# A change to a kernel

A Trainium2 kernel in raw Bass. Each change is traced through the code before it is run; then its result is given, and at the end why.

## The inputs

The reference program's inputs, by name, type and shape:

~~~text
x: float32 [3125, 16]
src: int32 [103125]
dst: int32 [103125]
edge_attr_16: float32 [103125, 16]
edge_attr_6: float32 [103125, 6]
edge_type_8: int32 [103125]
L0_gnn_W1: float32 [16, 48]
L0_gnn_b1: float32 [48]
L0_gnn_W2: float32 [48, 32]
L0_gnn_b2: float32 [32]
L0_gnn_Wfc: float32 [32, 16]
L0_gnn_bfc: float32 [16]
L1_gnn_kW1: float32 [6, 128]
L1_gnn_kb1: float32 [128]
L1_gnn_kW2: float32 [128, 128]
L1_gnn_kb2: float32 [128]
L1_gnn_kW3: float32 [128, 256]
L1_gnn_kb3: float32 [256]
L1_gnn_root_W: float32 [4, 16, 16]
L1_gnn_root_b: float32 [4, 16]
L2_gnn_W1: float32 [8, 16, 32]
L2_gnn_root1: float32 [16, 32]
L2_gnn_b1: float32 [32]
L2_gnn_W2: float32 [8, 32, 16]
L2_gnn_root2: float32 [32, 16]
L2_gnn_b2: float32 [16]
L3_gnn_W_msg: float32 [16, 256]
L3_gnn_b_msg: float32 [256]
L3_gnn_W_attn: float32 [16, 256]
L3_gnn_b_attn: float32 [256]
~~~

## The kernel

This version passes the check below. Parts that the changes do not touch are left out, as marked.

~~~python
from contextlib import ExitStack
import concourse.bass as bass
from concourse import mybir
F32 = mybir.dt.float32
F16 = mybir.dt.float16
BF16 = mybir.dt.bfloat16
I32 = mybir.dt.int32
ALU = mybir.AluOpType
ACT = mybir.ActivationFunctionType
AX_X = mybir.AxisListType.X
P = 128
N, E, LAT = 3125, 103125, 16
NP, NT = 125, 25
COLS = -(-E // P)
CH = 26
NCH = COLS // CH
HALF = NCH // 2
PAIRS = CH // 2
REL = 8
KD = 128
DEPTH = 4
EPS = 1e-5
BIG = 3.0e38
SKIP = 4096
J3 = 13
N3 = COLS // J3
CC = 256
STAGES = [("gcn1", 16, "plain"), ("gcn2", 32, "plain")] + [(f"nnconv{i}", 16, "mlp") for i in range(DEPTH)] \
    + [("rgcn1", 32, "weighted"), ("rgcn2", 16, "weighted")]
NEAR, FAR = 5, 5
BLOCK = NEAR * P
PICK = {"gcn1": (10, 2), "gcn2": (12, 4)}
PICK.update({f"nnconv{i}": (8, 2) for i in range(DEPTH)})
MAXPICK = max(m for m, _ in PICK.values())
assert BLOCK * FAR >= N
assert NP * NT == N and NCH * CH == COLS and N3 * J3 == COLS and NCH % 2 == 1
def over_chunks(eng, body):
    body(0, 0)
    body(1, 1)
    with eng.Fori(1, HALF) as turn:
        body(turn * 2, 0)
        body(turn * 2 + 1, 1)
    body(NCH - 1, 0)
def over_chunks3(eng, body):
    body(0, 0)
    body(1, 1)
    with eng.Fori(1, N3 // 2 - 1) as turn:
        body(turn * 2, 0)
        body(turn * 2 + 1, 1)
    body(N3 - 2, 0)
    body(N3 - 1, 1)
H_RING, W_RING = 3, 4
W_BANKS = (0, 1, 4, 5)
H1_BANKS, H2_BANKS = (2, 3, 6), (4, 5, 7)
def ring(size, s, i):
    while i < 0:
        i, s = i + PAIRS, 1 - s
    return (i + s * (PAIRS % size)) % size
def ago(size, s, i):
    b = 1
    while ring(size, s, i - b) != ring(size, s, i):
        b += 1
    return b
def known(k):
    return isinstance(k, int)
def half(k):
    return k // 2
def build(nc, x, src, srcT, dst, ends, etype, eaT, efT, W1, b1, W2, b2, Wfc, bfc, kW1, kb1, kW2, kb2, kW3, kb3,
          rootW, rootb, RW1, Rroot1, Rb1, RW2, Rroot2, Rb2, Wm, bm, Wa, ba, out, upto=9):
    with ExitStack() as ctx:
        def sb(name, shape, dt=F32):
            return ctx.enter_context(nc.sbuf_tensor(name, shape, dt))
        def sem(name):
            return ctx.enter_context(nc.semaphore(name))
        def dram(name, shape, dt=F32):
            return nc.dram_tensor(name, shape, dt, kind="Internal").ap()
# ... lines 77 to 86 left out
        pick_index = dram("pick_index", [COLS * P], F16)
        h2_dram = dram("h2_dram", [KD, COLS * P])
        rel_index = dram("rel_index", [P, COLS], I32)
        tables = [table16, table32] + [table16] * DEPTH + [rel32, rel16]
# ... lines 91 to 100 left out
        X = sb("X", [NP, NT, 16])
# ... lines 102 to 117 left out
        ARENA = 40700
        pick_mask = sb("pick_mask", [P, COLS, FAR], BF16)
        neg_lanes = sb("neg_lanes", [P, NEAR])
        lanes = sb("lanes", [P, NEAR])
        arena = sb("arena", [P, ARENA])
        at = [0]
        def carve(parts, *shape, dt=F32):
# ... lines 125 to 133 left out
            if dt != F32:
                v = v.bitcast(dt)
                v = v[:, 0:full]
            if len(shape) == 2:
                v = v.rearrange("p (a b) -> p a b", a=shape[0])
            if len(shape) == 3:
                v = v.rearrange("p (a b c) -> p a b c", a=shape[0], b=shape[1])
            return v
# ... lines 142 to 150 left out
        h2s = [carve(KD, CH * P) for _ in range(2)]
# ... lines 152 to 155 left out
        pick_in = [carve(P, MAXPICK * P, dt=F16) for _ in range(2)]
# ... lines 157 to 208 left out
        AFTER_PEAK = at[0]
# ... lines 210 to 229 left out
        ps = ctx.enter_context(nc.psum_tensor("ps", [P, 8, 512], F32))
# ... lines 231 to 236 left out
        paced = sem("paced")
# ... lines 238 to 243 left out
        agg_gathered = sem("agg_gathered")
# ... lines 245 to 255 left out
        h1_ready = sem("h1_ready"); h1_made = sem("h1_made")
# ... lines 257 to 259 left out
        pick_loaded = [sem(f"pick_loaded{s}") for s in range(2)]
        off_made = sem("off_made"); lanes_made = sem("lanes_made")
        hot_made = sem("hot_made"); picked = sem("picked"); masked = sem("masked"); kept_rows = sem("kept_rows")
        h2_stored = [sem(f"h2_stored{s}") for s in range(2)]; h2_loaded = [sem(f"h2_loaded{s}") for s in range(2)]
# ... lines 264 to 284 left out
        DENSE = [(16, [(W1s[:, :], 48, 2)]), (48, [(W2s[:, :], 32, 2)]), (32, [(Wfcs[:, :], 16, 2)])] \
            + [(16, [(rootWs[:, i, :], 16, 7)]) for i in range(DEPTH)] \
            + [(16, [(Rroot1s[:, :], 32, 4)]), (32, [(Rroot2s[:, :], 16, 4)])]
        REL_W = {7: (RW1s[:, :, :].rearrange("p r c -> p (r c)"), 256), 8: (RW2s[:, :, :].rearrange("p r c -> p (r c)"), 128)}
        GROUP = 4
        NG = -(-NT // GROUP)
        def dense_out(bank, width, t):
            per = 512 // width
            return ps[0:NP, bank + t // per, (t % per) * width:(t % per + 1) * width]
        def dense_all(bank, width):
            per = 512 // width
            for t0 in range(0, NT, per):
                n = min(per, NT - t0)
                yield t0, n, ps[0:NP, bank + t0 // per, 0:n * width].rearrange("p (t c) -> p t c", c=width)
        block = ctx.enter_context(nc.Block())
        def span_bank(width):
            return 6
        def gather_base(st):
            cols = sum(CH - PICK.get(STAGES[i][0], (0, 0))[0] for i in range(st))
            return [16 * cols * (HALF + 1), 16 * cols * HALF]
        def pick_groups(st):
            m, groups = PICK[STAGES[st][0]]
            per = m // groups
            return [(g, CH - m + g * per, per, (2 if STAGES[st][2] == "mlp" else 0) + g) for g in range(groups)]
        def groups_before(st):
            return NCH * sum(PICK.get(STAGES[i][0], (0, 0))[1] for i in range(st))
        LOADS = [
            (dsti[:, :], dst), (typei[:, :], etype), (srci[:, :], src), (srcTi[:, :], srcT),
            (firstrow_i[:, :], ends[0:1, :].broadcast_to([P, P])),
            (lastrow_i[:, :], ends[1:2, :].broadcast_to([P, P])),
            (X[:, :, :], x.rearrange("(p t) c -> p t c", t=NT)),
            (W1s[:, :], W1), (W2s[:, :], W2), (Wfcs[:, :], Wfc),
# ... lines 317 to 321 left out
            (Rroot1s[:, :], Rroot1), (Rroot2s[:, :], Rroot2),
            (b1s[:, :], b1.rearrange("(a n) -> a n", a=1).broadcast_to([NP, 48])),
            (b2s[:, :], b2.rearrange("(a n) -> a n", a=1).broadcast_to([NP, 32])),
            (bfcs[:, :], bfc.rearrange("(a n) -> a n", a=1).broadcast_to([NP, 16])),
            (Rb1s[:, :], Rb1.rearrange("(a n) -> a n", a=1).broadcast_to([NP, 32])),
            (Rb2s[:, :], Rb2.rearrange("(a n) -> a n", a=1).broadcast_to([NP, 16])),
            (rootbs[:, :, :].rearrange("p d o -> p (d o)"),
             rootb.rearrange("(a d) o -> a (d o)", a=1).broadcast_to([NP, DEPTH * 16])),
        ]
        TABLE_FROM = [None] * 8
        @block.sync
        def _(sp):
# ... lines 334 to 352 left out
            for st, (name, C, kind) in enumerate(STAGES[:upto]):
# ... lines 354 to 369 left out
                D = CH - m
                if m:
                    sp.wait_ge(table_written, 16 * (st + 1))
                    full = N // P
                    tf = table_f.rearrange("p a b -> p (a b)")[:, 0:FAR * NEAR * C].rearrange("p (b c) -> p b c", c=C)
                    sp.dma_start(tf[:, 0:full, :], tables[st][0:full * P, :].rearrange("(b p) c -> p b c", p=P))\
                        .then_inc(table_back, 16)
                    sp.dma_start(tf[0:N - full * P, full, :], tables[st][full * P:N, :]).then_inc(table_back, 16)
                ib = [16 * (HALF + 1) * st, 16 * HALF * st]
                gb = gather_base(st)
                pick_v = pick_index.rearrange("(a k n) -> a k n", a=1, k=NCH)
                h2_v = h2_dram.rearrange("c (k n) -> c k n", k=NCH)
                def store(k, s):
                    sp.wait_ge(rows_scanned, NCH * st + k + 1)
                    sp.dma_start(sums_v[:, k, :], scanned_rows[s][:, 0:CH * C // 32, :].rearrange("p a b -> p (a b)"))\
                        .then_inc(stored[s], 16)
                def body(k, s):
                    if not isinstance(k, int) or k >= 2:
                        sp.wait_ge(gathered[s], half(k) * (16 * D) + gb[s])
                    elif st:
                        sp.wait_ge(gathered[s], gb[s])
                    sp.dma_start(index[:, s, :], idx_v[:, k, :]).then_inc(index_loaded[s], 16)
                    if m:
                        if not known(k) or st or k >= 2:
                            sp.wait_ge(hot_made, k * NEAR + (NEAR * NCH * st - NEAR))
                    if st == 0 and (not known(k) or k >= 2):
                        sp.wait_ge(h1_ready, k * PAIRS - PAIRS)
                    if kind == "mlp":
                        if not known(k) or k >= 2:
                            sp.wait_ge(w_ready, k * PAIRS + (NCH * PAIRS * (st - 2) - PAIRS))
                        elif st > 2:
                            sp.wait_ge(w_ready, NCH * PAIRS * (st - 2))
                        elif k == 0:
                            sp.wait_ge(h2_stored[0], 16 * (HALF + 1))
                            sp.wait_ge(h2_stored[1], 16 * HALF)
                    if m:
                        sp.dma_start(pick_in[s][:, 0:m * P], pick_v[:, k, D * P:CH * P].broadcast_to([P, m * P]))\
                            .then_inc(pick_loaded[s], 16)
                    if st == 0:
                        sp.dma_start(eaTs[s], ea_v[:, k, :]).then_inc(ea_loaded[s], 16)
                        if not known(k) or k >= 1:
                            store_h2(k - 1, 1 - s)
                    if kind == "mlp":
                        sp.dma_start(h2s[s], h2_v[:, k, :]).then_inc(h2_loaded[s], 16)
                    if not isinstance(k, int) or k >= 2:
                        store(k - 2, s)
                if st:
                    sp.wait_ge(agg_gathered, 16 * NT * st)
                def store_h2(k, s):
                    sp.wait_ge(h2_made, k * PAIRS + PAIRS)
                    sp.dma_start(h2_v[:, k, :], h2s[s]).then_inc(h2_stored[s], 16)
                over_chunks(sp, body)
                if st == 0:
                    store_h2(NCH - 1, 0)
                store(NCH - 2, 1)
                store(NCH - 1, 0)
            sp.wait_ge(table_ready, 9)
            sp.dma_start(table16.rearrange("(p t) c -> p t c", t=NT), X[:, :, :]).then_inc(table_written, 16)
            for half_, (w, b) in enumerate(((Wa, ba), (Wm, bm))):
                sp.dma_start(Wcat[0:16, half_, :], w).then_inc(Wcat_loaded, 16)
                sp.dma_start(Wcat[16:17, half_, :], b.rearrange("(a n) -> a n", a=1)).then_inc(Wcat_loaded, 16)
            sp.wait_ge(zeros_made, 1)
            for t in range(NT):
                sp.dma_start(attn_table[t * NP:(t + 1) * NP, :], zeros).then_inc(zeroed, 16)
            src3 = src.rearrange("p (k u) -> p k u", u=J3)
            end3 = end_index.rearrange("p (k u) -> p k u", u=J3)
            neg3 = neg_flags.rearrange("p (k u) -> p k u", u=J3)
            ef3 = efT.rearrange("c (k n) -> c k n", k=N3)
            def load_end(k, s):
                if not known(k) or k >= 2:
                    sp.wait_ge(scattered, k * (16 * J3) - 16 * J3)
                sp.dma_start(end_of[:, s, :], end3[:, k, :]).then_inc(end_loaded[s], 16)
# ... lines 442 to 462 left out
        def _(pool):
# ... lines 464 to 466 left out
            nc.gpsimd.memset(ident[:, :], 0.0).then_inc(pre_pool, 1)
            pool.wait_ge(pre_pool, 4)
            nc.gpsimd.affine_select(out=ident[:, :], in_=ident[:, :], compare_op=ALU.not_equal, fill=1.0, base=0,
                                    pattern=[[-1, P]], channel_multiplier=1).then_inc(pre_pool, 1)
            pool.wait_ge(rowno_made, 1)
            pool.wait_ge(pre_dma, 16 * 9)
            for t in range(NT + 1):
                if t >= 2:
                    pool.wait_ge(pre_pe2, t - 1)
                nc.gpsimd.indirect_dma_start(edge_rows[t % 2][:, :], None, dst_rows,
                                             bass.IndirectOffsetOnAxis(rowno[:, t:t + 1], 0)).then_inc(pre_gather[t % 2], 16)
            for st, (name, C, kind) in enumerate(STAGES[:upto]):
                ib = [16 * (HALF + 1) * st, 16 * HALF * st]
                pool.wait_ge(table_written, 16 * (st + 1))
                def body(k, s):
                    pool.wait_ge(index_loaded[s], half(k) * 16 + (ib[s] + 16))
                    if kind == "mlp":
                        if not isinstance(k, int) or k >= 2:
                            pool.wait_ge(prod_done, k * PAIRS + (NCH * PAIRS * (st - 2) - PAIRS))
                    elif not isinstance(k, int) or k >= 2:
                        taken = st if st < 2 else st - DEPTH
                        pool.wait_ge(rows_taken, k + (NCH * taken - 1))
                    if not isinstance(k, int):
                        pool.wait_ge(paced, k + (1 + (NCH - 3) * st - 2))
                        nc.gpsimd.tensor_tensor(pace[0:1, 0:1], pace[0:1, 1:2], pace[0:1, 1:2], ALU.add).then_inc(paced, 1)
                    for u in range(CH - PICK.get(name, (0, 0))[0]):
                        r = rows[s].rearrange("p a b -> p (a b)")
                        nc.gpsimd.indirect_dma_start(r[:, u * C:(u + 1) * C], None, tables[st],
                                                     bass.IndirectOffsetOnAxis(index[:, s, u:u + 1], 0))\
                            .then_inc(gathered[s], 16)
                over_chunks(pool, body)
                pool.wait_ge(stored[0], 16 * (HALF + 1) * (st + 1))
                pool.wait_ge(stored[1], 16 * HALF * (st + 1))
                aggf = agg.rearrange("p a b -> p (a b)")
                for t in range(NT):
                    nc.gpsimd.indirect_dma_start(aggf[:, t * C:(t + 1) * C], None, sums16 if C == 16 else sums32,
                                                 bass.IndirectOffsetOnAxis(last_edge[:, t:t + 1], 0)).then_inc(agg_gathered, 16)
            pool.wait_ge(table_written, 16 * 9)
            paced0 = 1 + (NCH - 3) * len(STAGES)
            def gather3(k, s):
                for u in range(J3):
                    nc.gpsimd.indirect_dma_start(xrows[s][:, u * 16:(u + 1) * 16], None, table16,
                                                 bass.IndirectOffsetOnAxis(index[:, s, u:u + 1], 0)).then_inc(x_gathered[s], 16)
            def scatter3(s):
                for u in range(J3):
                    nc.gpsimd.indirect_dma_start(attn_table, bass.IndirectOffsetOnAxis(end_of[:, s, u:u + 1], 0),
                                                 end_rows[:, u, :], None, bounds_check=N - 1, oob_is_err=False)\
                        .then_inc(scattered, 16)
            for k in range(2):
                pool.wait_ge(L3_loaded[k], 48)
                gather3(k, k)
            pool.wait_ge(zeroed, 16 * NT)
            def body3(k, s):
                pool.wait_ge(peaked, k + 1)
                if not known(k) or k >= 1:
                    pool.wait_ge(num_done, k)
                d3, n3, p3 = (a.rearrange("p (c u) -> p c u", u=J3 + 1) for a in (decay, attn_neg, peak))
                nc.gpsimd.tensor_tensor(d3[:, :, 1:J3 + 1], p3[:, :, 0:J3], n3[:, :, 1:J3 + 1], ALU.add).then_inc(decay_begun, 1)
                if not known(k) or k >= 1:
                    pool.wait_ge(end_loaded[1 - s], half(k + 1) * 16)
                    pool.wait_ge(rows_made, k * 3)
                if not known(k) or k + 2 < N3:
                    pool.wait_ge(scored, k * J3 + J3)
                    pool.wait_ge(L3_loaded[s], half(k) * 48 + 96)
                if not known(k):
                    pool.wait_ge(paced, k + (paced0 - 2))
                    nc.gpsimd.tensor_tensor(pace[0:1, 0:1], pace[0:1, 1:2], pace[0:1, 1:2], ALU.add).then_inc(paced, 1)
                if not known(k) or k >= 1:
                    scatter3(1 - s)
                if not known(k) or k + 2 < N3:
                    gather3(k + 2, s)
            over_chunks3(pool, body3)
            pool.wait_ge(end_loaded[1], 16 * (N3 // 2))
            pool.wait_ge(rows_made, 3 * N3)
            scatter3(1)
            pool.wait_ge(scattered, 16 * J3 * N3)
            pool.wait_ge(own_cleared, 1)
            nc.gpsimd.indirect_dma_start(own, None, attn_table, bass.IndirectOffsetOnAxis(fix_index[:, :], 0),
                                         bounds_check=N - 1, oob_is_err=False).then_inc(tail_gather, 16)
            pool.wait_ge(fixed, 1)
            nc.gpsimd.indirect_dma_start(attn_table, bass.IndirectOffsetOnAxis(fix_index[:, :], 0), both, None,
                                         bounds_check=N - 1, oob_is_err=False).then_inc(tail_scatter, 16)
        @block.scalar
        def _(act):
            def dense_copies(d):
                cin = DENSE[d][0]
                for g in range(NG):
                    n = min(GROUP, NT - g * GROUP) * NP
                    act.wait_ge(transposed, NG * d + g + 1)
                    if d and g == 0:
                        act.wait_ge(dense_done, d)
                    nc.scalar.activation(featT[0:cin, g * GROUP * NP:g * GROUP * NP + n], ps[0:cin, g % 2, 0:n],
                                         ACT.Copy).then_inc(featT_ready, 1)
            def sqrt(n):
                act.wait_ge(to_sqrt, n)
                nc.scalar.activation(stat[:, 3, :], stat[:, 2, :], ACT.Sqrt).then_inc(sqrt_done, 1)
            sqrt(1)
            def hots(st, k, s):
                name = STAGES[st][0]
                m, groups = PICK[name]
                gb_ = groups_before(st)
                act.wait_ge(pick_loaded[s], half(k) * 16 + (16 * ((HALF + 1) if s == 0 else HALF) * st + 16))
                act.wait_ge(picked, (k * groups + (gb_ - groups)) if not known(k) or k >= 2 else gb_)
                for near in range(NEAR + 1):
                    if near < NEAR:
                        act.wait_ge(hot_made, k * NEAR + (NEAR * NCH * st + max(near - 1, 0)))
                        nc.scalar.activation(far_off[near % 2][:, 0:m * P], pick_in[s][:, 0:m * P], ACT.Abs,
                                             bias=neg_lanes[:, near:near + 1]).then_inc(off_made, 1)
                    if near:
                        act.wait_ge(off_made, k * NEAR + (NEAR * NCH * (st - 2) + near))
                        nc.scalar.activation(hot[s][:, near - 1, 0:m * P], far_off[(near - 1) % 2][:, 0:m * P], ACT.Relu,
                                             bias=1.0, scale=-1.0).then_inc(hot_made, 1)
            def make_h1(q, s, i):
                slot = ring(H_RING, s, i)
                act.wait_ge(h1_ready, q + 1)
                b = ago(H_RING, s, i)
                if not known(q) or q >= b:
                    act.wait_ge(h2_ready, q + (1 - b))
                nc.scalar.activation(h1s[slot], ps[:, H1_BANKS[slot], 0:2 * P], ACT.Gelu_apprx_tanh, bias=kb1s[:, 0:1])\
                    .then_inc(h1_made, 1)
            def make_h2(q, s, i):
                act.wait_ge(h2_ready, q + 1)
                slot, place = ring(H_RING, s, i), (i % PAIRS) * 2 * P
                nc.scalar.activation(h2s[s if i >= 0 else 1 - s][:, place:place + 2 * P], ps[:, H2_BANKS[slot], 0:2 * P],
                                     ACT.Gelu_apprx_tanh, bias=kb2s[:, 0:1]).then_inc(h2_made, 1)
            def mlp(k, s):
                for i in range(PAIRS):
                    q = k * PAIRS + i
                    make_h1(q, s, i)
                    if not (known(k) and q < 2):
                        make_h2(k * PAIRS + (i - 2), s, i - 2)
                    if i == 1 and (not known(k) or k >= 2):
                        act.wait_ge(h2_stored[s], half(k) * 16)
            over_chunks(act, mlp)
            make_h2(NCH * PAIRS - 2, 0, PAIRS - 2)
            make_h2(NCH * PAIRS - 1, 0, PAIRS - 1)
            dense_copies(0)
            dense_copies(1)
            dense_copies(2)
            sqrt(2)
            for d in range(DEPTH):
                if upto <= 2 + d:
                    return
                dense_copies(3 + d)
                st = 2 + d
                def chunk(k, s):
                    if not known(k) or k + 1 < NCH:
                        hots(st, k + 1, 1 - s)
                    o = scanned_rows[s].rearrange("p a b -> p (a b)")[:, 0:CH * 16].rearrange("p (u c) -> p u c", c=16)
                    so = scan_out.rearrange("p a b -> p (a b)")[:, 0:16 * (CH + 1)].rearrange("p (c u) -> p c u", u=CH + 1)
                    act.wait_ge(scanned, k + (NCH * st + 1))
                    act.wait_ge(stored[s], half(k) * 16 + 16 * ((HALF + 1) if s == 0 else HALF) * st)
                    nc.scalar.activation(o, so[:, :, 1:CH + 1].rearrange("p c u -> p u c"), ACT.Copy).then_inc(rows_scanned, 1)
                act.wait_ge(lanes_made, 1)
                hots(st, 0, 0)
                over_chunks(act, chunk)
                act.wait_ge(to_gelu, d + 1)
                nc.scalar.activation(nodes[:, :, :], tmp[:, :, 0:16], ACT.Gelu_apprx_tanh).then_inc(gelu_done, 1)
            sqrt(3)
            for n, d in enumerate((7, 8)):
                if upto <= 6 + n:
                    return
                dense_copies(d)
                w = REL_W[d][1]
                for t in range(NT):
                    act.wait_ge(y_ready, NT * n + t + 1)
                    nc.scalar.activation(ysb[:, t, 0:w], ps[0:NP, 2 + t % 2, 0:w], ACT.Copy).then_inc(y_taken, 1)
            sqrt(4)
            n3 = attn_neg.rearrange("p (c u) -> p c u", u=J3 + 1)
            p3 = peak.rearrange("p (c u) -> p c u", u=J3 + 1)
            d3 = decay.rearrange("p (c u) -> p c u", u=J3 + 1)
            def make_neg(k, s):
                act.wait_ge(L3_loaded[s], half(k) * 48 + 48)
                nc.scalar.activation(n3[:, :, 1:J3 + 1], neg_in[s].unsqueeze(1).broadcast_to([P, CC, J3]), ACT.Copy)\
                    .then_inc(neg_made, 1)
            def body3(k, s):
# ... lines 643 to 671 left out
        def _(pe):
            pe.wait_ge(loaded, 16 * len(LOADS))
            pe.wait_ge(pre_pool, 5)
            pe.wait_ge(below_made, 1)
# ... lines 676 to 706 left out
            def picks(st, k, s):
                name, C, kind = STAGES[st]
                m, groups = PICK[name]
                calls = []
                def tile(g, per, bank, t):
                    def go():
                        if g == 0 and t == 0:
                            pe.wait_ge(hot_made, k * NEAR + (NEAR * NCH * st + NEAR))
                        if t == 0:
                            before = groups_before(st) + g + 1 - groups
                            if not known(k) or k * groups + before > 0:
                                pe.wait_ge(masked, k * groups + before)
                        to = ps[:, bank, t * FAR * C:(t + 1) * FAR * C]
                        c = g * per + t
                        for near in range(NEAR):
                            for q in range(3):
                                part = table_p[q].rearrange("p a b -> p (a b)")[:, 0:FAR * NEAR * C]\
                                    .rearrange("p (n x) -> p n x", n=NEAR)
                                mm = nc.tensor.matmul(to, hot[s][:, near, c * P:(c + 1) * P], part[:, near, :],
                                                      start=(near == 0 and q == 0), stop=(near == NEAR - 1 and q == 2))
                        if t == per - 1:
                            mm.then_inc(picked, 1)
                    return go
                for g, c0, per, bank in pick_groups(st):
                    for t in range(per):
                        calls.append(tile(g, per, bank, t))
                return calls
            def start_picks(st):
                pe.wait_ge(parts_made, 3 * st + 3)
                for tile in picks(st, 0, 0):
                    tile()
            def span_sums(st, C):
                pe.wait_ge(rows_scanned, NCH * (st + 1))
                last = scanned_rows[0].rearrange("p a b -> p (a b)")[:, (CH - 1) * C:CH * C]
                for t in range(NT):
                    m = nc.tensor.matmul(dense_out(span_bank(C), C, t), spans[:, t:t + NT * (NP - 1) + 1:NT], last,
                                         start=True, stop=True)
                m.then_inc(spans_summed, 1)
            for st, (name, C, kind) in enumerate(STAGES[:upto]):
                if kind == "mlp":
# ... lines 747 to 749 left out
                    def third(q, b, s, i):
                        before = ago(W_RING, s, i)
                        if not known(q) or q0 + q >= before:
                            pe.wait_ge(prod_done, q + (q0 + 1 - before))
                        nc.tensor.matmul(ps[:, b, :], ones3[:, :], kb3w[:, :, :].rearrange("p a b -> p (a b)"),
                                         start=True, stop=False, skip_group_check=True)
                        for j in range(2):
                            m = nc.tensor.matmul(ps[:, b, j * CC:(j + 1) * CC], h2s[s][:, (2 * i + j) * P:(2 * i + j + 1) * P], kW3s[:, :],
                                                 start=False, stop=(j == 1), skip_group_check=True)
                        m.then_inc(w_ready, 1)
                    start_picks(st)
                    def body(k, s):
                        lb = [16 * (HALF + 1) * d, 16 * HALF * d]
                        pe.wait_ge(h2_loaded[s], half(k) * 16 + (lb[s] + 16))
                        tiles = picks(st, k + 1, 1 - s) if not known(k) or k + 1 < NCH else []
                        for i in range(PAIRS):
                            third(k * PAIRS + i, W_BANKS[ring(W_RING, s, i)], s, i)
                            if i >= PAIRS - 1 - len(tiles) and tiles and i < PAIRS - 1:
                                tiles[i - (PAIRS - 1 - len(tiles))]()
                    over_chunks(pe, body)
                if st == 0:
                    start_picks(st)
                    def first(q, s, i):
                        b = ago(H_RING, s, i)
                        if not known(q) or q >= b:
                            pe.wait_ge(h1_made, q + (1 - b))
                        nc.tensor.matmul(ps[:, H1_BANKS[ring(H_RING, s, i)], 0:2 * P], kW1s[:, :],
                                         eaTs[s][:, i * 2 * P:(i + 1) * 2 * P], start=True, stop=True).then_inc(h1_ready, 1)
                    def second(q, s, i):
                        slot, b = ring(H_RING, s, i), ago(H_RING, s, i)
                        pe.wait_ge(h1_made, q + 1)
                        if not known(q) or q >= b:
                            pe.wait_ge(h2_made, q + (1 - b))
                        nc.tensor.matmul(ps[:, H2_BANKS[slot], 0:2 * P], kW2s[:, :], h1s[slot], start=True, stop=True)\
                            .then_inc(h2_ready, 1)
                    def body0(k, s):
                        pe.wait_ge(ea_loaded[s], half(k) * 16 + 16)
                        tiles = picks(0, k + 1, 1 - s) if not known(k) or k + 1 < NCH else []
                        for i in range(PAIRS):
                            q = k * PAIRS + i
                            first(q, s, i)
                            if i >= PAIRS - len(tiles):
                                tiles[i - (PAIRS - len(tiles))]()
                            if not (known(k) and q < 2):
                                second(k * PAIRS + (i - 2), s, i - 2)
                    over_chunks(pe, body0)
# ... lines 796 to 799 left out
                    def body1(k, s):
                        if not known(k) or k + 1 < NCH:
                            for tile in picks(1, k + 1, 1 - s):
                                tile()
# ... lines 804 to 814 left out
            RING = 7
            def body3(k, s):
                pe.wait_ge(L3_loaded[s], half(k) * 48 + 48)
                for u in range(J3):
                    back_ = RING if u >= RING else (RING - 1 if u < J3 - RING else J3)
                    if not known(k) or k * J3 + u - back_ >= 0:
                        pe.wait_ge(scored, k * J3 + (u - back_ + 1))
                    nc.tensor.matmul(ps[:, u % RING, :], efTs[s][:, u * P:(u + 1) * P],
                                     Wcat.rearrange("p a b -> p (a b)"), start=True, stop=True).then_inc(wa_ready, 1)
# ... lines 824 to 841 left out
        def _(dve):
            v = nc.vector
            n_made = [0]
            def step(ins):
                ins.then_inc(made, 1)
                n_made[0] += 1
                dve.wait_ge(made, n_made[0])
            v.memset(nexti, -1).then_inc(nexti_cleared, 1)
            v.memset(pace[:, :], 0.0).then_inc(paced, 1)
            step(v.memset(ones3[:, :], 1.0))
            step(v.memset(ones1, 1.0))
            dve.wait_ge(loaded, 16 * len(LOADS))
            step(v.tensor_copy(kb3p[:, 0, :], kb3s[:, :]))
            step(v.tensor_tensor(kb3r[:, 0, :], kb3s[:, :], kb3p[:, 0, :], ALU.subtract))
# ... lines 856 to 965 left out
            def over_t(a, c):
                return a.unsqueeze(2).broadcast_to([NP, NT, c])
            def over_c(b, n, c):
                return b.unsqueeze(1).broadcast_to([NP, n, c])
            n_sqrt = [0]
            def root(from_):
                from_.then_inc(to_sqrt, 1)
                n_sqrt[0] += 1
                dve.wait_ge(sqrt_done, n_sqrt[0])
                step(v.reciprocal(stat[:, 1, :], stat[:, 3, :]))
            def layernorm(y, square=None):
                sq = tmp[:, :, 32:48] if square is None else square
                step(v.tensor_reduce(stat[:, 0, :], y, AX_X, ALU.add))
                step(v.tensor_scalar(stat[:, 0, :], stat[:, 0, :], 1.0 / 16, None, ALU.mult))
                step(v.tensor_tensor(y, y, over_t(stat[:, 0, :], 16), ALU.subtract))
                step(v.tensor_tensor(sq, y, y, ALU.mult))
                step(v.tensor_reduce(stat[:, 0, :], sq, AX_X, ALU.add))
                root(v.tensor_scalar(stat[:, 2, :], stat[:, 0, :], 1.0 / 16, EPS, ALU.mult, ALU.add))
                step(v.tensor_tensor(X[:, :, :], y, over_t(stat[:, 1, :], 16), ALU.mult))
            def flat(C, a):
                return a.rearrange("p a b -> p (a b)")[:, 0:NT * C].rearrange("p (t c) -> p t c", c=C)
            def finish_sums(st, C):
                a = flat(C, agg)
                dve.wait_ge(agg_gathered, 16 * NT * (st + 1))
                step(v.tensor_tensor(a, a, over_t(has[:, :], C), ALU.mult))
                dve.wait_ge(spans_summed, st + 1)
                for t0, n, piece in dense_all(6, C):
                    step(v.tensor_tensor(a[:, t0:t0 + n, :], a[:, t0:t0 + n, :], piece, ALU.add))
                return a
            def add_dense(d, y, bank, width, other=None):
                dve.wait_ge(dense_done, d + 1)
                for t0, n, piece in dense_all(bank, width):
                    step(v.tensor_tensor(y[:, t0:t0 + n, :], (y if other is None else other)[:, t0:t0 + n, :], piece, ALU.add))
            def edge_sums(st, C, kind):
# ... lines 1000 to 1005 left out
                k0 = NCH * st
                name = STAGES[st][0]
                m, groups = PICK.get(name, (0, 0))
                D = CH - m
                gb = gather_base(st)
                def make_hot(k, s):
                    if kind == "mlp":
                        return
                    dve.wait_ge(pick_loaded[s], half(k) * 16 + (16 * ((HALF + 1) if s == 0 else HALF) * st + 16))
                    if not known(k) or k >= 2 or st:
                        dve.wait_ge(picked, k * groups + (groups_before(st) - (groups if (not known(k) or k >= 2) else k * groups)))
                    for near in range(NEAR):
                        v.tensor_scalar(hot[s][:, near, 0:m * P], pick_in[s][:, 0:m * P], lanes[:, near:near + 1], None,
                                        ALU.is_equal).then_inc(hot_made, 1)
                def keep(k, s):
                    r = rows[s].rearrange("p a b -> p (a b)")[:, 0:CH * C].rearrange("p (u c) -> p u c", c=C)
                    mask = pick_mask[:, :, :].rearrange("p (k u) f -> p k u f", u=CH)
                    gb_ = groups_before(st)
                    for g, c0, per, bank in pick_groups(st):
                        dve.wait_ge(picked, k * groups + (gb_ + g + 1))
                        kk = kept[g % 2][:, 0:per * FAR * C]
                        if not known(k) or k * groups + gb_ + g >= 2:
                            dve.wait_ge(kept_rows, k * groups + (gb_ + g - 1))
                        v.tensor_tensor(kk.rearrange("p (u f c) -> p u f c", u=per, f=FAR),
                                        ps[:, bank, 0:per * FAR * C].rearrange("p (u f c) -> p u f c", u=per, f=FAR),
                                        mask[:, k, c0:c0 + per, :].unsqueeze(3).broadcast_to([P, per, FAR, C]),
                                        ALU.mult).then_inc(masked, 1)
                        dve.wait_ge(masked, k * groups + (gb_ + g + 1))
                        v.tensor_reduce(r[:, c0:c0 + per, :], kk.rearrange("p (u f c) -> p u c f", u=per, f=FAR),
                                        AX_X, ALU.add).then_inc(kept_rows, 1)
                if m:
                    if st == 0:
                        pass
                    dve.wait_ge(table_back, 32 * (st + 1))
                    tf, tr = (a.rearrange("p a b -> p (a b)")[:, 0:FAR * NEAR * C].rearrange("p (f n c) -> p n f c", n=NEAR, c=C)
                              for a in (table_f, table_r))
                    tp = [a.rearrange("p a b -> p (a b)")[:, 0:FAR * NEAR * C].rearrange("p (n f c) -> p n f c", n=NEAR, c=C)
                          for a in table_p]
                    def part(q, frm):
                        for near in range(NEAR):
                            i_ = v.tensor_copy(tp[q][:, near], frm[:, near])
                            if near < NEAR - 1:
                                step(i_)
                        i_.then_inc(parts_made, 1)
                        dve.wait_ge(parts_made, 3 * st + q + 1)
                    def rest(q, frm):
                        for near in range(NEAR):
                            step(v.tensor_tensor(tr[:, near], frm[:, near], tp[q][:, near], ALU.subtract))
                    part(0, tf)
                    rest(0, tf)
                    part(1, tr)
                    rest(1, tr)
                    part(2, tr)
                    make_hot(0, 0)
                step(v.memset(sfl3[:, :, 0:1], 0.0))
                v.memset(sin3[:, :, 0:1], 0.0).then_inc(carried, 1)
                def body(k, s):
                    r = rows[s].rearrange("p a b -> p (a b)")[:, 0:CH * C].rearrange("p (u c) -> p u c", c=C)
                    o = scanned_rows[s].rearrange("p a b -> p (a b)")[:, 0:CH * C].rearrange("p (u c) -> p u c", c=C)
                    flags = notstart[:, :].rearrange("p (k u) -> p k u", u=CH)[:, k, :]
                    if not isinstance(k, int) or k0 + k >= 1:
                        dve.wait_ge(scanned, k + k0)
                    v.tensor_scalar(sfl3[:, :, 1:CH + 1], flags.unsqueeze(1).broadcast_to([P, C, CH]), 1.0, None,
                                    ALU.mult).then_inc(flags_made, 1)
                    if kind == "mlp":
                        dve.wait_ge(gathered[s], half(k) * (16 * D) + (gb[s] + 16 * D))
                        if m:
                            dve.wait_ge(kept_rows, k * groups + (groups_before(st) + groups))
                        for i in range(PAIRS + 1):
                            b = (PAIRS * s + i) % 2
                            if i < PAIRS:
                                q = k * PAIRS + i
                                dve.wait_ge(w_ready, q + (q0 + 1))
                                if not isinstance(q, int) or q0 + q >= 2:
                                    dve.wait_ge(reduced, q + (q0 - 1))
                                v.tensor_tensor(prod[b].rearrange("p t (i o) -> p t i o", i=16),
                                                ps[:, W_BANKS[ring(W_RING, s, i)], :].rearrange("p (t i o) -> p t i o", t=2, i=16),
                                                r[:, 2 * i:2 * i + 2, :].unsqueeze(3).broadcast_to([P, 2, 16, 16]),
                                                ALU.mult).then_inc(prod_done, 1)
                            if i:
                                q = k * PAIRS + i - 1
                                dve.wait_ge(prod_done, q + (q0 + 1))
                                v.tensor_reduce(sin3[:, :, 2 * i - 1:2 * i + 1].rearrange("p o t -> p t o"),
                                                prod[1 - b].rearrange("p t (i o) -> p t o i", i=16), AX_X, ALU.add)\
                                    .then_inc(reduced, 1)
                        dve.wait_ge(reduced, k * PAIRS + (q0 + PAIRS))
                    else:
                        dve.wait_ge(gathered[s], half(k) * (16 * D) + (gb[s] + 16 * D))
                        if m:
                            dve.wait_ge(kept_rows, k * groups + (groups_before(st) + groups))
                        to = sin3[:, :, 1:CH + 1].rearrange("p c u -> p u c")
                        if kind == "weighted":
                            w = weight[:, :].rearrange("p (k u) -> p k u", u=CH)[:, k, :]
                            v.tensor_tensor(to, r, w.unsqueeze(2).broadcast_to([P, CH, C]), ALU.mult).then_inc(rows_taken, 1)
                        else:
                            v.tensor_copy(to, r).then_inc(rows_taken, 1)
                        dve.wait_ge(rows_taken, k + (NCH * taken + 1))
                    dve.wait_ge(flags_made, k + (k0 + 1))
                    dve.wait_ge(carried, k + (k0 + st + 1))
                    if not isinstance(k, int) or k0 + k >= 1:
                        dve.wait_ge(rows_scanned, k + k0)
                    v.tensor_tensor_scan(sout, sfl, sin, 0.0, ALU.mult, ALU.add).then_inc(scanned, 1)
                    dve.wait_ge(scanned, k + (k0 + 1))
                    v.tensor_copy(sin3[:, :, 0:1], sout3[:, :, CH:CH + 1]).then_inc(carried, 1)
                    if kind == "mlp":
                        return
                    sb0 = 16 * ((HALF + 1) if s == 0 else HALF) * st
                    if not isinstance(k, int) or k >= 2 or st:
                        dve.wait_ge(stored[s], half(k) * 16 + sb0)
                    v.tensor_copy(o, sout3[:, :, 1:CH + 1].rearrange("p c u -> p u c")).then_inc(rows_scanned, 1)
                def chunk(k, s):
                    if m and (not known(k) or k + 1 < NCH):
                        make_hot(k + 1, 1 - s)
                    body(k, s)
                    if m and (not known(k) or k + 1 < NCH):
                        keep(k + 1, 1 - s)
                if m:
                    keep(0, 0)
                over_chunks(dve, chunk)
                dve.wait_ge(carried, k0 + NCH + st + 1)
            step(v.memset(table_f.rearrange("p a b -> p (a b)"), 0.0))
            root(v.tensor_scalar(stat[:, 2, :], deg[:, :], 1.0, None, ALU.add))
            step(v.tensor_copy(dinv[:, :], stat[:, 1, :]))
            f16 = feat[:, :, 0:16]
            v.tensor_tensor(f16, X[:, :, :], over_t(dinv[:, :], 16), ALU.mult).then_inc(table_ready, 1)
            edge_sums(0, 16, "plain")
            a = finish_sums(0, 16)
            step(v.tensor_tensor(a, a, f16, ALU.add))
            dve.wait_ge(table_written, 16)
            v.tensor_tensor(f16, a, over_t(dinv[:, :], 16), ALU.mult).then_inc(feat_ready, 1)
            add_dense(0, tmp[:, :, 0:48], 2, 48, other=b1s[:, :].unsqueeze(1).broadcast_to([NP, NT, 48]))
            v.tensor_scalar(feat[:, :, 0:48], tmp[:, :, 0:48], 0.0, None, ALU.max).then_inc(feat_ready, 1)
            dve.wait_ge(dense_done, 2)
# ... lines 1139 to 1195 left out
            U = J3 + 1
# ... lines 1197 to 1209 left out
            def score(k, s):
                dve.wait_ge(x_gathered[s], half(k) * (16 * J3) + 16 * J3)
                if not known(k) or k >= 2:
                    dve.wait_ge(rows_made, k * 3 - 3)
                for u in range(J3):
                    dve.wait_ge(wa_ready, k * J3 + (u + 1))
                    to = scores[s].rearrange("p a (i o u) -> p a i o u", i=16, o=16)[:, :, :, :, u + 1]
                    x_ = xrows[s][:, u * 16:(u + 1) * 16].unsqueeze(1).unsqueeze(3).broadcast_to([P, 2, 16, 16])
                    v.tensor_tensor(to, ps[:, u % 7, :].rearrange("p (a i o) -> p a i o", a=2, i=16), x_,
                                    ALU.mult).then_inc(scored, 1)
# ... lines 1220 to 1292 left out
_INS = ["x", "src", "srcT", "dst", "dst_ends", "edge_type_8", "eaT", "efT", "L0_gnn_W1", "L0_gnn_b1", "L0_gnn_W2", "L0_gnn_b2",
# ... lines 1294 to 1296 left out
def kernel(**inputs):
# ... lines 1298 to 1302 left out
    def edges(v, fill):
        tail = _np.full((pad,) + v.shape[1:], fill, v.dtype)
        return _np.concatenate([v, tail]).reshape((P, COLS) + v.shape[1:])
# ... lines 1306 to 1313 left out
    for name in _INS:
        v = _np.ascontiguousarray(a[name])
        arrays["in_" + name] = v
        args.append(nc.dram_tensor("in_" + name, v.shape, mybir.dt.from_np(v.dtype), kind="ExternalInput").ap())
    out = nc.dram_tensor("out_0", (N, LAT), F32, kind="ExternalOutput").ap()
# ... lines 1319 to 1322 left out
~~~

## The check

Each version is built for the chip and then run in the instruction-level simulator with its race detector on. The run must end, and the outputs must be finite and agree with the reference within bounds. A version can fail by a data race, a semaphore race, a deadlock, NaN or inf, wrong values, a read of memory that it has not written, or a refusal by the build. The simulator fills memory that was never written with NaN and refuses most reads of bytes that still belong to an earlier tile.

## Change 1, to the kernel above

~~~diff
--- before.py
+++ after.py
@@ -37,9 +37,11 @@
 def over_chunks(eng, body):
     body(0, 0)
     body(1, 1)
-    with eng.Fori(1, HALF) as turn:
+    with eng.Fori(1, HALF - 1) as turn:
         body(turn * 2, 0)
         body(turn * 2 + 1, 1)
+    body(NCH - 3, 0)
+    body(NCH - 2, 1)
     body(NCH - 1, 0)
 def over_chunks3(eng, body):
     body(0, 0)
@@ -389,9 +391,9 @@
                     elif st:
                         sp.wait_ge(gathered[s], gb[s])
                     sp.dma_start(index[:, s, :], idx_v[:, k, :]).then_inc(index_loaded[s], 16)
-                    if m:
-                        if not known(k) or st or k >= 2:
-                            sp.wait_ge(hot_made, k * NEAR + (NEAR * NCH * st - NEAR))
+                    more = m and (not known(k) or k + 1 < NCH)
+                    if more and (not known(k) or st or k >= 1):
+                        sp.wait_ge(hot_made, k * NEAR + NEAR * NCH * st)
                     if st == 0 and (not known(k) or k >= 2):
                         sp.wait_ge(h1_ready, k * PAIRS - PAIRS)
                     if kind == "mlp":
@@ -402,25 +404,24 @@
                         elif k == 0:
                             sp.wait_ge(h2_stored[0], 16 * (HALF + 1))
                             sp.wait_ge(h2_stored[1], 16 * HALF)
-                    if m:
-                        sp.dma_start(pick_in[s][:, 0:m * P], pick_v[:, k, D * P:CH * P].broadcast_to([P, m * P]))\
-                            .then_inc(pick_loaded[s], 16)
+                    if more:
+                        load_pick(k + 1, 1 - s)
                     if st == 0:
                         sp.dma_start(eaTs[s], ea_v[:, k, :]).then_inc(ea_loaded[s], 16)
-                        if not known(k) or k >= 1:
-                            store_h2(k - 1, 1 - s)
                     if kind == "mlp":
                         sp.dma_start(h2s[s], h2_v[:, k, :]).then_inc(h2_loaded[s], 16)
                     if not isinstance(k, int) or k >= 2:
                         store(k - 2, s)
                 if st:
                     sp.wait_ge(agg_gathered, 16 * NT * st)
-                def store_h2(k, s):
-                    sp.wait_ge(h2_made, k * PAIRS + PAIRS)
-                    sp.dma_start(h2_v[:, k, :], h2s[s]).then_inc(h2_stored[s], 16)
+                def load_pick(k, s):
+                    sp.dma_start(pick_in[s][:, 0:m * P], pick_v[:, k, D * P:CH * P].broadcast_to([P, m * P]))\
+                        .then_inc(pick_loaded[s], 16)
+                if m:
+                    if st:
+                        sp.wait_ge(hot_made, NEAR * NCH * st)
+                    load_pick(0, 0)
                 over_chunks(sp, body)
-                if st == 0:
-                    store_h2(NCH - 1, 0)
                 store(NCH - 2, 1)
                 store(NCH - 1, 0)
             sp.wait_ge(table_ready, 9)
@@ -487,7 +488,7 @@
                         taken = st if st < 2 else st - DEPTH
                         pool.wait_ge(rows_taken, k + (NCH * taken - 1))
                     if not isinstance(k, int):
-                        pool.wait_ge(paced, k + (1 + (NCH - 3) * st - 2))
+                        pool.wait_ge(paced, k + (1 + (NCH - 5) * st - 2))
                         nc.gpsimd.tensor_tensor(pace[0:1, 0:1], pace[0:1, 1:2], pace[0:1, 1:2], ALU.add).then_inc(paced, 1)
                     for u in range(CH - PICK.get(name, (0, 0))[0]):
                         r = rows[s].rearrange("p a b -> p (a b)")
@@ -498,11 +499,13 @@
                 pool.wait_ge(stored[0], 16 * (HALF + 1) * (st + 1))
                 pool.wait_ge(stored[1], 16 * HALF * (st + 1))
                 aggf = agg.rearrange("p a b -> p (a b)")
+                if st == 0:
+                    pool.wait_ge(h1_ready, NCH * PAIRS)
                 for t in range(NT):
                     nc.gpsimd.indirect_dma_start(aggf[:, t * C:(t + 1) * C], None, sums16 if C == 16 else sums32,
                                                  bass.IndirectOffsetOnAxis(last_edge[:, t:t + 1], 0)).then_inc(agg_gathered, 16)
             pool.wait_ge(table_written, 16 * 9)
-            paced0 = 1 + (NCH - 3) * len(STAGES)
+            paced0 = 1 + (NCH - 5) * len(STAGES)
             def gather3(k, s):
                 for u in range(J3):
                     nc.gpsimd.indirect_dma_start(xrows[s][:, u * 16:(u + 1) * 16], None, table16,
@@ -589,17 +592,23 @@
                 slot, place = ring(H_RING, s, i), (i % PAIRS) * 2 * P
                 nc.scalar.activation(h2s[s if i >= 0 else 1 - s][:, place:place + 2 * P], ps[:, H2_BANKS[slot], 0:2 * P],
                                      ACT.Gelu_apprx_tanh, bias=kb2s[:, 0:1]).then_inc(h2_made, 1)
+            def store_h2(k, s):
+                act.wait_ge(h2_made, k * PAIRS + PAIRS)
+                act.dma_start(h2_dram.rearrange("c (k n) -> c k n", k=NCH)[:, k, :], h2s[s]).then_inc(h2_stored[s], 16)
             def mlp(k, s):
                 for i in range(PAIRS):
                     q = k * PAIRS + i
                     make_h1(q, s, i)
                     if not (known(k) and q < 2):
                         make_h2(k * PAIRS + (i - 2), s, i - 2)
+                    if i == 1 and (not known(k) or k >= 1):
+                        store_h2(k - 1, 1 - s)
                     if i == 1 and (not known(k) or k >= 2):
                         act.wait_ge(h2_stored[s], half(k) * 16)
             over_chunks(act, mlp)
             make_h2(NCH * PAIRS - 2, 0, PAIRS - 2)
             make_h2(NCH * PAIRS - 1, 0, PAIRS - 1)
+            store_h2(NCH - 1, 0)
             dense_copies(0)
             dense_copies(1)
             dense_copies(2)
@@ -610,8 +619,8 @@
                 dense_copies(3 + d)
                 st = 2 + d
                 def chunk(k, s):
-                    if not known(k) or k + 1 < NCH:
-                        hots(st, k + 1, 1 - s)
+                    if not known(k) or k + 2 < NCH:
+                        hots(st, k + 2, s)
                     o = scanned_rows[s].rearrange("p a b -> p (a b)")[:, 0:CH * 16].rearrange("p (u c) -> p u c", c=16)
                     so = scan_out.rearrange("p a b -> p (a b)")[:, 0:16 * (CH + 1)].rearrange("p (c u) -> p c u", u=CH + 1)
                     act.wait_ge(scanned, k + (NCH * st + 1))
@@ -619,6 +628,7 @@
                     nc.scalar.activation(o, so[:, :, 1:CH + 1].rearrange("p c u -> p u c"), ACT.Copy).then_inc(rows_scanned, 1)
                 act.wait_ge(lanes_made, 1)
                 hots(st, 0, 0)
+                hots(st, 1, 1)
                 over_chunks(act, chunk)
                 act.wait_ge(to_gelu, d + 1)
                 nc.scalar.activation(nodes[:, :, :], tmp[:, :, 0:16], ACT.Gelu_apprx_tanh).then_inc(gelu_done, 1)
@@ -764,8 +774,8 @@
                         tiles = picks(st, k + 1, 1 - s) if not known(k) or k + 1 < NCH else []
                         for i in range(PAIRS):
                             third(k * PAIRS + i, W_BANKS[ring(W_RING, s, i)], s, i)
-                            if i >= PAIRS - 1 - len(tiles) and tiles and i < PAIRS - 1:
-                                tiles[i - (PAIRS - 1 - len(tiles))]()
+                            if 2 <= i < 2 + len(tiles):
+                                tiles[i - 2]()
                     over_chunks(pe, body)
                 if st == 0:
                     start_picks(st)
@@ -1057,6 +1067,7 @@
                     rest(1, tr)
                     part(2, tr)
                     make_hot(0, 0)
+                    make_hot(1, 1)
                 step(v.memset(sfl3[:, :, 0:1], 0.0))
                 v.memset(sin3[:, :, 0:1], 0.0).then_inc(carried, 1)
                 def body(k, s):
@@ -1114,8 +1125,8 @@
                         dve.wait_ge(stored[s], half(k) * 16 + sb0)
                     v.tensor_copy(o, sout3[:, :, 1:CH + 1].rearrange("p c u -> p u c")).then_inc(rows_scanned, 1)
                 def chunk(k, s):
-                    if m and (not known(k) or k + 1 < NCH):
-                        make_hot(k + 1, 1 - s)
+                    if m and (not known(k) or k + 2 < NCH):
+                        make_hot(k + 2, s)
                     body(k, s)
                     if m and (not known(k) or k + 1 < NCH):
                         keep(k + 1, 1 - s)
~~~

### Trace

1. Hunks, in order.
 - `over_chunks`: the loop covers turns 1..13; chunks 28 and 29 become Python integers.
 - Sync `body`: the `pick_in` load moves one chunk ahead as `load_pick(k + 1, 1 - s)`, with a new `hot_made` wait; `store_h2` leaves.
 - Sync stage end: `load_pick(0, 0)` goes before the loop; the final `store_h2` goes.
 - Pool: `paced` constants use NCH - 5; a stage 0 `h1_ready` wait comes before the `agg` gathers.
 - Scalar `mlp`: `store_h2` is issued here, increments `h2_stored`.
 - Scalar `chunk`: `hots` run two chunks ahead, `hots(st, 1, 1)` in front.
 - PE: mlp pick tiles move to i = 2..9 (banks 2, 3).
 - Vector: `make_hot(1, 1)` in front, `make_hot(k + 2, s)` in `chunk`.

2. Constants: COLS = 806, NCH = 31, HALF = 15, PAIRS = 13. Chunks run 0, 1, then 2..27 in the loop, then 28 (slot 0), 29 (slot 1), 30 (slot 0). Parity and count hold. Known 28 and 29 satisfy every `k >= 2` test, so they keep their waits; `k + 1 < NCH` and `k + 2 < NCH` can only be false from 29 on, all known integers.

3. Does `paced` still match? The register trips are 26 per stage, which is NCH - 5. At st 0, k = 2 the wait is 2 + 1 - 2 = 1, met by Vector's memset. At k = 27 it is 26: one plus 25 earlier trips. At st 1, k = 2 it is 27 = 1 + 26. `paced0` is 209 after eight stages; `body3` at k = 2 waits for 209. This closes.

4. Sync `pick_in`. `load_pick(k + 1, 1 - s)` overwrites the slot of chunk k - 1. `sp.wait_ge(hot_made, k * NEAR + NEAR * NCH * st)` needs the hots of chunks 0..k-1. At st 0: k = 0 has no wait and fills the unused slot 1; k = 1 waits for 5 (chunk 0); k = 29 waits for 145 and loads 30; k = 30 loads nothing. For st > 0, `load_pick(0, 0)` waits for 155 * st, all hots of earlier stages, and k = 0 repeats it. In the mlp stages `hot_made` follows the Relu, which waited on `off_made` of the Abs that reads `pick_in`. Loads per slot are 16 and 15, as the `pick_loaded` formulas expect. `load_pick` is defined before `over_chunks(sp, body)` is called. A second load on one slot starts only after the hots that waited for the first, so no two DMAs mix in one `pick_loaded`.

5. Are `hot` slots safe two chunks ahead? `make_hot(k + 2, s)` overwrites the slot of chunk k and waits for `picked` at (k + 2) * groups + before - groups, the picks of chunks 0..k. For k = 0, 1 at st 1 the formula reduces to `groups_before(st)`. The Scalar `hots` use the same bounds: chunk 2 waits for gb_ + groups, which is chunk 0; chunk 1 for gb_. `picked` rises on the last matmul of a group; the Trainium skill's TensorE page says matmuls complete in program order. `far_off` reuse: near 0 of chunk k waits for `hot_made` 5k + 155 st, hence for the preceding chunk's Relus. The DVE-to-ACT handover at st 2 starts with a wait for 310, all Vector increments.

6. Deadlock on Vector, stages 0 and 1? In `chunk(k)`, `make_hot(k + 2)` needs `load_pick(k + 2)` in Sync body(k + 1). That body needs `hot_made` 5(k + 1), so chunk k, already made; gathers of chunk k - 1, already consumed; at st 0 `h1_ready` 13k, firsts of chunks 0..k-1, whose PE bodies need hots only up to chunk k. Sync body(k) ends with store(k - 2), whose `rows_scanned` is already there. `make_hot(1, 1)` needs only Sync body(0), which waits at st 0 for nothing from this stage and at st 1 only for stage 0 totals. `make_hot` also finds its `picked` already reached, as `keep(k)` waited for it in the preceding turn. No cycle.

7. Deadlock on Scalar, mlp? In `chunk(k)`, `hots(k + 2)` needs Sync body(k + 1): `w_ready` of chunks 0..k-1, gathers of k - 1, hots of k. Scalar has already passed `scanned` for chunk k - 1, so that chunk's products and gathers are over. The `picked` wait needs picks(k), which PE runs in body(k - 1), or in `start_picks` for chunk 0. Those need hots(k) and `masked` of chunk k - 1, from `keep(k - 1)` in Vector's chunk(k - 2). All lie behind. The last call is `hots(30)` in chunk(28); body(29) loads it.

8. PE tiles: eight tiles at i = 2..9, all called; the former places were 4..11. Tile 0 waits for `hot_made` of chunk k + 1, produced by Scalar in chunk(k - 1), or in front for k = 0. The `masked` wait is for chunk k's keep, done after Vector's body(k - 1), which needs nothing later from PE than `w_ready` of chunk k - 1. Banks 2 and 3 stay disjoint from `W_BANKS` 0, 1, 4, 5. No wait points forward.

9. `store_h2` on Scalar. At i = 1, `make_h2` has just issued q = 13k - 1, the last pair of chunk k - 1. The wait is (k - 1) * 13 + 13 = 13k, met on completion by that instruction. Chunk 0 is stored at k = 1. For k = 2 the next line waits `h2_stored[0]` >= 16, before i = 2 first writes slot 0 again. Slot totals are 256 and 240, matching Sync's stage 2 waits `16 * (HALF + 1)` and `16 * HALF`. Each slot's previous store is awaited before the next, so increments do not mix. The Trainium skill's DMA page allows plain DMAs from ACT as HWDGE, and both ends are SBUF and DRAM. The final `store_h2` follows both last `make_h2` calls.

10. What did Sync's removed `h2_made` wait also order? Formerly the last stores, hence `stored`, came after all of `h2_made`, so Pool's stage 0 `agg` gathers came after every `h1` matmul. If `agg` shares arena bytes with `eaTs`, that order is now lost. The new `pool.wait_ge(h1_ready, NCH * PAIRS)` waits for 403, all reads of `eaTs`. PE's firsts depend on Scalar, Sync loads and picks, not on these gathers, so it cannot block. The arena lines are left out, so sharing with `h1s` or `h2s` cannot be settled here. Sync's own `eaTs` reload keeps its `h1_ready` wait.

11. Later PSUM use after stage 0: `span_sums` writes bank 6, an H1 bank. `second` waits for `h1_made`, so PE gets past the bank's readers first, provided the tail `second` calls in lines 796 to 799 are there. Dense output reaches bank 4 only after `dense_copies`, which follow Scalar's last `make_h2`. The Trainium skill's bank rule is kept.

12. Weighing: every changed count and order closes on printed lines. The riskiest access is the `agg` gather once the stores no longer follow `h2_made`; `pool.wait_ge(h1_ready, NCH * PAIRS)` closes it for `eaTs`. The residual risk is hidden arena sharing. The forecast is a pass.

Verdict before the run: it passes the check (chance of passing: 82 in 100).

### Result

The version passed the check.

## Why change 1 passed

A near version failed with a data race:

~~~text
RaceCondition: Single-core race (core 0)
WRITE(arena) without proper synchronization with prior op READ(arena) which is PE instruction #5465, but this WRITE is only synchronized with PE instructions through #5455. The current op is SDMA packets on SWDGE queue 0 (qPoolDynamic) engines 2,3,4,5,6 (#522 on engine 0).
Prior Instruction I-9757 :  PE Matmult wait:S[h1_made]>=392 out=[dt.float32@ps_set+1536:[[4096, 128], [1, 256]]] in=[dt.float32@arena_set+28544:[[40700, 6], [1, 256]], dt.float32@kW1s_set:[[128, 6], [1, 128]]] start_tensor_calc=True stop_tensor_calc=True tile_size=(32, 128) tile_position=(0, 0)  update:S[h1_ready]++1
[cut]
~~~

From that version to this one:

~~~diff
--- before.py
+++ after.py
@@ -500,4 +500,6 @@
                 pool.wait_ge(stored[1], 16 * HALF * (st + 1))
                 aggf = agg.rearrange("p a b -> p (a b)")
+                if st == 0:
+                    pool.wait_ge(h1_ready, NCH * PAIRS)
                 for t in range(NT):
                     nc.gpsimd.indirect_dma_start(aggf[:, t * C:(t + 1) * C], None, sums16 if C == 16 else sums32,
~~~

The easiest place to break is the end of stage 0. In the earlier kernel Sync ran `store_h2(NCH - 1, 0)` before the last two `store` calls. Its wait for `h2_made` 403 put every `first` matmul ahead of the last `stored`, and so ahead of Pool's `agg` gathers. The change moves that store to Scalar. The chain through `stored` then needs only the scans, whose last picks, for chunk 30, PE issues during chunk 29. The `first` matmuls of chunk 30 may still be reading `eaTs`.

The near version lacks only `pool.wait_ge(h1_ready, NCH * PAIRS)`. Its message gives a Pool-queue write to `arena` against a PE read of 6 partitions by 256 columns with `kW1s`, which is `first` reading `eaTs`. The wait `h1_made` >= 392 and output at 1536 (bank 3) match pair 394, i = 4 of chunk 30. The message does not name the written view; the line that cures it makes `agg` the likely one. The arena layout is not printed.

The rule comes from the message: a write needs ordering after a prior read of the same bytes. `h1_ready` rises on each such matmul, so 403 = 31 * 13 covers all of them. The simulator pass does not settle the chip.

The trace in hindsight. The forecast was right. Step 10 decided it: it found the order lost with Sync's `h2_made` wait and closed it with the 403 wait, the very line the near version lacks. Step 10 left arena sharing open; the near message settles that a Pool DMA write overlaps `eaTs` bytes, and the pass leaves no reported race with `h1s` or `h2s`. Step 11 rested on left-out lines for the tail `second` calls; the pass supports it in the simulator only.

To carry over. When a store moves from one queue to another, list what its wait ordered for later instructions on the old queue and for queues waiting on them, above all for buffers carved from one arena, and find the new wait that covers the last reader.
